# A change to a kernel

A Trainium2 kernel in raw Bass. Each change is traced through the code before it is run; then its result is given, and at the end why.

## The inputs

From the reference program:

~~~python
kernel_name = 'mk_xattn_ffn_d2_seqx_r4_c2a5bc'
~~~

The reference program's inputs, by name, type and shape:

~~~text
x: float32 [2, 1024, 256]
ctx_768: float32 [2, 77, 192]
mask_BxS2_bk0: bool [2, 77]
L0_xattn_ln_x_g: float32 [192]
L0_xattn_ln_x_b: float32 [192]
L0_xattn_ln_l_g: float32 [256]
L0_xattn_ln_l_b: float32 [256]
L0_xattn_qn_g: float32 [64]
L0_xattn_kn_g: float32 [64]
L0_xattn_Wq: float32 [256, 256]
L0_xattn_Wkv: float32 [512, 192]
L0_xattn_Wlkv: float32 [512, 256]
L0_xattn_Wo: float32 [256, 256]
L0_xattn_bo: float32 [256]
L0_ffn_W1: float32 [1024, 256]
L0_ffn_b1: float32 [1024]
L0_ffn_W2: float32 [256, 1024]
L0_ffn_b2: float32 [256]
L0_ffn_scale: float32 []
L1_xattn_Wq: float32 [256, 512]
L1_xattn_Wk: float32 [192, 512]
L1_xattn_Wv: float32 [192, 512]
L1_xattn_Wo: float32 [512, 256]
L1_xattn_bo: float32 [256]
L1_ffn_router_w: float32 [8, 256]
L1_ffn_w1: float32 [8, 256, 1024]
L1_ffn_b1: float32 [8, 1024]
L1_ffn_w2: float32 [8, 1024, 256]
L1_ffn_b2: float32 [8, 256]
~~~

## The kernel

This version passes the check below. Parts that the changes do not touch are left out, as marked.

~~~python
from contextlib import ExitStack
import concourse.bass as bass
from concourse import mybir
F32 = mybir.dt.float32
F32R = mybir.dt.float32r
BF16 = mybir.dt.bfloat16
I32 = mybir.dt.int32
U32 = mybir.dt.uint32
U8 = mybir.dt.uint8
ALU = mybir.AluOpType
ACT = mybir.ActivationFunctionType
AX = mybir.AxisListType
B, S, D, DC, SC = 2, 1024, 256, 192, 77
NT = B * S // 128
# ... lines 15 to 18 left out
NE = 8
CAP = 257
NEG = -1.0e30
# ... lines 22 to 28 stand in the diff
SIDE_RATE = (1.0, 1.4, 1.4, 1.0, 1.0, 1.0, 1.0, 1.0)
def f(ap):
    return ap.bitcast(F32)
def merge(main, *sides):
    owed = [0.0] * len(sides)
    for _ in main:
        for i, (side, per) in enumerate(sides):
            owed[i] += per
            while owed[i] >= 1.0:
                owed[i] -= 1.0
                next(side, None)
def both(*streams):
    for s_ in streams:
        yield from s_
def spaced(*streams):
    for s_ in streams:
        yield from s_
        yield
def drain(*streams):
    for s_ in both(*streams):
        pass
def steps(stream, n):
    for _ in range(n):
        next(stream, None)
def idle(n):
    for _ in range(n):
# ... lines 55 to 65 stand in the diff
            return root.enter_context(nc.semaphore(name))
        ps = root.enter_context(nc.psum_tensor("ps", [128, 8, 512], F32))
        bank = [ps[:, i, :] for i in range(8)]
# ... lines 69 to 142 left out
        HALVES = [(wqk, wqk_in, slice(0, 256)), (wv, wv_in, slice(0, 256)), (wqk, wqk_in, slice(256, 512)), (wo, wo_in, slice(0, 256))]
# ... lines 144 to 165 left out
        xf = s3("xf", [128, 2, 512])
        yr = s3("yr", [128, 4, D])
# ... lines 168 to 176 left out
        yr2 = s3("yr2", [128, 4, D])
        xf2 = s3("xf2", [128, 2, 512])
# ... lines 179 to 181 left out
        sC = Arena(sc_at)
        sc = sC("sc", [128, NT, NE])
        ss = sC("ss", [128, 2, NT])
        tri = sC("tri", [128, 2, 128], BF16)
        same = sC("same", [128, 128], BF16)
        ones = sC("ones", [128, 128])
        io = sC("io", [128, 128], I32)
        cj = sC("cj", [128, 10], I32)
# ... lines 190 to 196 stand in the diff
        sW = Arena(wr_at)
        wr = [sW(f"wr{j}", [128, 2048]) for j in range(2)]
        scb = sc[:, :, :].rearrange("p (b t) e -> p b t e", b=B)
        s4 = Arena(R0.at)
        mk = s4("mk", [128, 2, 128])
        mkb = s4("mkb", [128, 3, NT, NE], BF16)
# ... lines 203 to 205 left out
        pos = s4("pos", [128, NT, NE])
# ... lines 207 to 209 left out
        oh = [s4(f"oh{b}", [128, 8, 128], BF16) for b in range(B)]
        bv = [s4(f"bv{i}", [128, NT, 3, 5], BF16) for i in range(2)]
        idx = s4("idx", [128, NE, 5], U32)
        gate = s4("gate", [128, NE, 5])
# ... lines 214 to 217 left out
        he = [s4(f"he{i}", [128, 8, 516], F32R) for i in range(2)]
        het = [s4(f"het{i}", [128, 516]) for i in range(2)]
        ye = [s4(f"ye{i}", [128, 5, D]) for i in range(2)]
# ... lines 221 to 231 stand in the diff
        d_ln = sem("d_ln")
        d_wqk = sem("d_wqk")
        d_wv = sem("d_wv")
# ... lines 235 to 240 left out
        d_lrow = [sem(f"d_lrow{b}") for b in range(B)]
# ... lines 242 to 244 left out
        d_yd = sem("d_yd")
# ... lines 246 to 268 left out
        g_vals = sem("g_vals")
# ... lines 270 to 292 left out
        p_rT = sem("p_rT")
        p_rl = sem("p_rl")
        p_repT = sem("p_repT")
        p_sel = sem("p_sel")
        p_ix = sem("p_ix")
# ... lines 298 to 329 left out
        v_rnd = sem("v_rnd")
# ... lines 331 to 334 left out
        v_sc = sem("v_sc")
        v_rep = sem("v_rep")
        v_sel = sem("v_sel")
# ... lines 338 to 343 stand in the diff
        v_wh = sem("v_wh")
        v_ye = sem("v_ye")
# ... lines 346 to 364 left out
        a_xf = sem("a_xf")
# ... lines 366 to 374 left out
        def tensor_program(pe):
            busy = [None] * 8
# ... lines 377 to 379 left out
            def clear(b):
                if busy[b]:
                    pe.wait_ge(*busy[b])
                    busy[b] = None
# ... lines 384 to 646 left out
            def values_out(banks):
                for b in range(B):
# ... lines 649 to 662 left out
                    for j, c0 in enumerate((0, 2, 4)):
# ... lines 664 to 667 left out
                        for c in range(c0, min(c0 + 2, 5)):
                            M = 128 if c < 4 else 104
# ... lines 670 to 682 left out
            def scores(n):
# ... lines 684 to 691 left out
                for u in range(2):
                    w_ = slice(308 * u, 308 * u + 308)
# ... lines 694 to 697 left out
            def product(n):
                b, T, m = n // 8, PT1[n % 2], 1 + n % 2
                K = [128, 128, 128, 128, 104]
                clear(m)
                pe.wait_ge(v_pT, n + 1)
                if n == 0:
                    pe.wait_ge(v_vw, 6)
                three(bank[m][:, 0:256], [((T[0][0:K[c], c, :], T[1][0:K[c], c, :]),
                                           (VW[0][0:K[c], b, c, :], VW[1][0:K[c], b, c, :])) for c in range(5)]).then_inc(p_pv, 1)
                busy[m] = (v_x1, n + 1)
            def attention1(g):
                if g == 0:
                    scores(0)
                    warm(7, 12)
                    scores(1)
                    warm(7, 7)
                    yield
                    yield
                for t in range(4):
                    n = 4 * g + t
                    if n + 2 < NT:
                        scores(n + 2)
                    yield
                    clear(6)
                    clear(7)
                    pe.wait_ge(g_pb, n + 1)
                    o = ps[:, 6:8, :].rearrange("p u n -> p (u n)")
                    for c in range(5):
                        op = pe.transpose(o[:, 128 * c:128 * c + 128], Pb[n % 3][:, 128 * c:128 * c + 128], ident[:, :])
                    op.then_inc(p_pT, 1)
                    busy[6] = busy[7] = (v_pT, n + 1)
                    yield
                    if n:
                        product(n - 1)
                        yield
                    yield
                if g == 3:
                    product(NT - 1)
            def route_norm(r):
                yield from idle(3)
            def route_pick(r, turn, lb, rb):
                t0, n = ROUTE[r]
                pe.wait_ge(a_z, 4 + r + 1)
# ... lines 741 to 758 stand in the diff
                if r == 0:
                    pe.wait_ge(d_rt, 48)
                pe.wait_ge(a_xf, turns(r))
                for t in range(n):
                    for k in range(2):
                        op = pe.matmul(bank[lb][:, 8 * t:8 * t + 8], turned(r, k, t), rw[:, k, :], start=k == 0, stop=k == 1)
                op.then_inc(p_rl, 1)
                busy[lb] = (v_lg, r + 1)
                yield
                yield
                if r >= 2:
                    clear(rb)
                    pe.wait_ge(v_rep, r + 1)
                    for i in range(n):
                        op = pe.transpose(bank[rb][:, 128 * i:128 * i + 128],
                                          rep[:, (t0 + i) % 8, :, :, :].rearrange("p r b e -> p (r b e)"), ident[:, :])
                    op.then_inc(p_repT, 1)
                    busy[rb] = (a_scT, r - 1)
                yield
# ... lines 778 to 833 left out
            sd = both(sd, queries(0, q_))
# ... lines 835 to 838 left out
            merge(attention1(0), (sd, 0.6))
            drain(sd)
            for g in range(1, 3):
                qs = queries(g + 1, q_)
# ... lines 843 to 851 stand in the diff
                    warm(1, 12)
                pe.wait_ge(v_sel, n + 1)
# ... lines 854 to 859 left out
            def prefix(m, src):
# ... lines 861 to 879 left out
            for m in (4, 5, 6):
                busy[m] = (v_sel, 11 + 4)
            def index(ex, lead=7, apart=3):
                yield from idle(lead)
                for b in range(B):
                    if b:
                        yield from idle(apart)
                    if b == 0:
                        clear(2)
                    pe.wait_ge(v_oh, 2 * ex + b + 1)
                    for t in range(8):
                        op = pe.matmul(bank[2][:, 15 * b:15 * b + 15], oh[b][:, t, :],
                                       bv[ex % 2][:, 8 * b + t, :, :].rearrange("p s v -> p (s v)"), start=t == 0, stop=t == 7)
                    op.then_inc(p_ix, 1)
                    yield
                busy[2] = (v_gate, ex + 1)
                yield
            def gathered(ex):
                g = gt[ex % 2]
                n = 0
                for c, ss_ in ((0, (0, 1, 4)), (1, (2, 3))):
                    for k in range(2):
                        m = 2 + k
                        clear(m)
# ... lines 904 to 912 left out
            def rows_out(ex, k0, banks):
                for b_, ss_ in banks:
                    clear(b_)
                    for i, s in enumerate(ss_):
                        c0, M = COLS[s]
                        for dc in range(2):
                            op = pe.transpose(bank[b_][0:M, 256 * i + 128 * dc:256 * i + 128 * dc + 128], yT[:, dc, c0:c0 + M],
                                              ident[:, :])
                    op.then_inc(p_yT, 1)
# ... lines 922 to 928 stand in the diff
                gT = GT[ex % 2]
                bk, cs = 4 + 2 * (m % 2) + c, slice(258 * c, 258 * c + 258)
                clear(bk)
                w_ = [slice(1024 * k + 128 * m, 1024 * k + 128 * m + 128) for k in range(2)]
                op = three(bank[bk][:, 0:258], [((wh1[0][:, w_[k]], wh1[1][:, w_[k]]), (gT[0][:, k, cs], gT[1][:, k, cs]))
                                                for k in range(2)])
                busy[bk] = (a_g, 32 + 8 * ex + m + 1)
# ... lines 936 to 995 left out
        def vector_program(v):
            made = {"st": 0}
            def step(op):
                op.then_inc(v_st, 1)
                made["st"] += 1
            def settle():
                v.wait_ge(v_st, made["st"])
            def norm(k, src, n0, n, P=128, twice=False):
# ... lines 1004 to 1015 left out
                v.tensor_scalar(rs[0:P, n0:n0 + n], mv[0:P, n0:n0 + n, 1], scale, eps, ALU.mult, ALU.add).then_inc(v_var, 1)
# ... lines 1017 to 1037 left out
            def split(g):
                for k in range(2):
# ... lines 1040 to 1045 left out
                    v.tensor_tensor(lo, tsp[k][:, :], f(hi), ALU.subtract).then_inc(v_xt, 1)
                    yield
            def ctx(b):
# ... lines 1049 to 1055 left out
                v.tensor_tensor(zc, zc, gc[:, 1, :], ALU.add).then_inc(v_cz, 1)
# ... lines 1057 to 1070 left out
            def proj(b, p, with_v):
# ... lines 1072 to 1078 left out
                def normed(gi):
                    v.wait_ge(g_rq, 4 * P + 2 * gi + 2)
                    if gi == 0 and P:
                        v.wait_ge(p_ht, 8 * P)
                    v.tensor_tensor(qkn[:, 4 * gi:4 * gi + 4, :, :, :].rearrange("p t h a d -> p (t h) a d"),
                                    qkr[gi][:, :, :].rearrange("p t (h d) -> p (t h) d", d=DH).unsqueeze(2).to_broadcast([128, 16, 2, DH]),
                                    ssq[:, 2, gi, :].unsqueeze(2).unsqueeze(3).to_broadcast([128, 16, 2, DH]),
                                    ALU.mult).then_inc(v_qkn, 1)
# ... lines 1087 to 1098 left out
            def head(b, h, pick):
                H, n = 4 * b + h, 0
                for gi in range(2):
# ... lines 1102 to 1105 left out
                    v.tensor_tensor(QB[0:64, h, c], bank[m][0:64, :], f(QA[0:64, h, c]), ALU.subtract).then_inc(v_qb, 1)
# ... lines 1107 to 1176 left out
            def lnf_centre(g):
# ... lines 1178 to 1187 left out
                if g % 2 == 0:
# ... lines 1189 to 1192 left out
                    v.tensor_tensor(yl, yb[0][0:17, 0, :], f(yh), ALU.subtract).then_inc(v_lr, 1)
# ... lines 1194 to 1202 left out
            def lower(call, k, half_, m):
                hi, lo = (xt[j][:, k, 512 * half_:512 * half_ + 512] for j in range(2))
                v.wait_ge(a_xt, 2 * (call - 4) + k + 1)
                v.tensor_tensor(lo, bank[m], f(hi), ALU.subtract).then_inc(v_xt, 1)
            def w1_lora(b, pick):
                for n in range(4):
# ... lines 1209 to 1218 left out
                    v.scalar_tensor_tensor(tsp[1 - n % 2][:, :], bank[pick(n)], scl[:, 0:1], w1[:, k, 512 * a:512 * a + 512],
                                           ALU.mult, ALU.add).then_inc(v_we, 1)
# ... lines 1221 to 1245 left out
            def ffn1(g):
                H = hT[g % 2]
                for m in range(8):
# ... lines 1249 to 1253 left out
                    if m % 2 == 0:
                        v.wait_ge(a_hT, rounded(False, g, m))
                        v.tensor_tensor(H[1][:, m, :], htmp[m % 3][:, :], f(H[0][:, m, :]), ALU.subtract).then_inc(v_hT, 1)
                    yield
            def ffn2(g, banks):
                for t in range(4):
# ... lines 1260 to 1264 left out
                    v.tensor_tensor(xs, bank[banks[t % 2]][:, 0:256], xs, ALU.add).then_inc(v_y, 1)
# ... lines 1266 to 1268 left out
            def keys_values(pick):
# ... lines 1270 to 1277 left out
                for n in range(8):
# ... lines 1279 to 1281 left out
                    v.tensor_tensor(WK[1][:, b, k, c], bank[pick(n)][:, 0:308], f(WK[0][:, b, k, c]), ALU.subtract).then_inc(v_wk, 1)
                    yield
            def values_out(banks):
# ... lines 1285 to 1287 left out
                for b in range(B):
# ... lines 1289 to 1294 left out
                    for j, c0 in enumerate((0, 2, 4)):
                        n, M = min(c0 + 2, 5) - c0, 128 if c0 < 4 else 104
                        v.wait_ge(a_vw, 3 * b + j + 1)
                        v.tensor_tensor(VW[1][0:M, b, c0:c0 + n, :],
                                        bank[banks[(1 + j) % 2]][0:M, 0:256 * n].rearrange("p (c n) -> p c n", c=n),
                                        f(VW[0][0:M, b, c0:c0 + n, :]), ALU.subtract).then_inc(v_vw, 1)
                        yield
            def moments(n0, n):
# ... lines 1303 to 1308 left out
                v.tensor_scalar(rs[:, n0:n0 + n], mv[:, n0:n0 + n, 1], 1.0, 1e-5, ALU.mult, ALU.add).then_inc(v_var, 1)
# ... lines 1310 to 1316 left out
            def scores(n):
# ... lines 1318 to 1324 left out
                v.tensor_tensor(Pb[n % 3][:, 0:616].rearrange("p (u h s) -> p u h s", u=2, h=4), pin,
                                sv.unsqueeze(3).to_broadcast([128, 2, 4, SC]), ALU.subtract).then_inc(v_sub, 1)
            def normed(n):
                v.wait_ge(a_exp, 144 + n + 1)
                step(v.tensor_reduce(sm[:, n % 3, 1, :], Pb[n % 3][:, 0:616].rearrange("p (h s) -> p h s", h=H1), AX.X, ALU.add))
                settle()
                v.reciprocal(sm[:, n % 3, 2, :], sm[:, n % 3, 1, :]).then_inc(v_rec, 1)
            def product(n):
                v.wait_ge(p_pv, 144 + n + 1)
                if n % 4 == 0:
                    v.wait_ge(a_z, n // 4 + 1)
                v.tensor_tensor(x[:, n, :], bank[1 + n % 2][:, 0:256], x[:, n, :], ALU.add).then_inc(v_x1, 1)
                v.wait_ge(v_x1, n + 1)
                step(v.bn_stats(stats[:, n, :], x[:, n, :]))
            def attention1(g):
                if g == 0:
                    scores(0)
                    scores(1)
                    yield
                    normed(0)
                    normed(1)
                    yield
                src = ps[:, 6:8, :].rearrange("p u n -> p (u n)")[:, 0:640].rearrange("p (c n) -> p c n", c=5)
                for t in range(4):
                    n = 4 * g + t
                    if n + 2 < NT:
                        scores(n + 2)
                    yield
# ... lines 1353 to 1364 stand in the diff
                t0, n = ROUTE[r]
# ... lines 1366 to 1384 stand in the diff
                wide = ss[:, 0, ts].unsqueeze(2).to_broadcast([128, n, NE])
                v.wait_ge(p_rl, r + 1)
                step(v.tensor_reduce(ss[:, 0, ts], lv, AX.X, ALU.max))
                settle()
                v.tensor_tensor(ls, lv, wide, ALU.subtract).then_inc(v_lg, 1)
                yield
                v.wait_ge(a_el, r + 1)
                step(v.tensor_reduce(ss[:, 1, ts], ls, AX.X, ALU.add))
                settle()
                step(v.reciprocal(ss[:, 0, ts], ss[:, 1, ts]))
                settle()
                v.tensor_tensor(s4_, ls, wide, ALU.mult).then_inc(v_sc, 1)
                v.wait_ge(v_sc, r + 1)
                v.tensor_copy(rep[:, t0 % 8:t0 % 8 + n, :, t0 // 8, :],
                              s4_.unsqueeze(2).to_broadcast([128, n, 8, NE])).then_inc(v_rep, 1)
                yield
# ... lines 1401 to 1469 left out
            sd, ns_ = both(sd, queries(0, q_)), both(idle(2), norm_n(2))
# ... lines 1471 to 1473 left out
            sd, cs_ = queries(1, q_), constants()
            merge(attention1(0), (sd, 0.6), (cs_, 0.5))
# ... lines 1476 to 1487 stand in the diff
            step(v.tensor_copy(dj[:, 9:10], cj[:, 9:10]))
            settle()
# ... lines 1490 to 1494 left out
            for n in range(10):
# ... lines 1496 to 1502 left out
                v.scalar_tensor_tensor(C_, bank[6][:, 0:1].bitcast(I32), 27 - 3 * n, Q_, ALU.logical_shift_left,
                                       ALU.bitwise_xor).then_inc(v_rnd, 1)
                v.wait_ge(v_rnd, n + 1)
# ... lines 1506 to 1523 left out
            v.tensor_tensor(mkb[:, 2], mkb[:, 2], mkb[:, 0], ALU.add).then_inc(v_sel, 1)
# ... lines 1525 to 1527 left out
            v.tensor_scalar(posf, posf, 1.0, None, ALU.subtract).then_inc(v_sel, 1)
# ... lines 1529 to 1532 left out
            v.tensor_tensor(blk[:, :, :, 1], past[:, :, :], blk[:, :, :, 2], ALU.subtract)
            v.tensor_scalar(blk[:, :, :, 0], past[:, :, :], -1.0, 1.0, ALU.mult, ALU.add)
            step(v.scalar_tensor_tensor(place[:, :, :], past[:, :, :], -128.0, pos[:, :, :], ALU.mult, ALU.add))
            settle()
            for b in range(B):
                ts = slice(8 * b, 8 * b + 8)
                op = v.scalar_tensor_tensor(place[:, ts, :], blk[:, ts, :, 2], b - 128.0, place[:, ts, :], ALU.mult, ALU.add)
# ... lines 1540 to 1546 stand in the diff
                v.tensor_tensor(bv[ex % 2][:, :, :, :], vals[:, :, ex, 0:5].unsqueeze(2).to_broadcast([128, NT, 3, 5]),
                                blk[:, :, ex, :].unsqueeze(3).to_broadcast([128, NT, 3, 5]), ALU.mult)
                for b in range(B):
                    ts = slice(8 * b, 8 * b + 8)
                    if ex:
                        v.wait_ge(p_ix, 2 * (ex - 1) + b + 1)
                    v.tensor_tensor(oh[b][:, :, :], slots[:, :].unsqueeze(1).to_broadcast([128, 8, 128]),
# ... lines 1554 to 1564 stand in the diff
                yield
            def gathered(ex):
                gT = GT[ex % 2]
                for n in range(4):
                    c, k = divmod(n, 2)
                    w_ = 258 if c == 0 else 256
                    cs = slice(258 * c, 258 * c + w_)
                    v.wait_ge(a_gT, 4 * ex + n + 1)
                    v.tensor_tensor(gT[1][:, k, cs], bank[2 + k][:, 0:w_], f(gT[0][:, k, cs]), ALU.subtract).then_inc(v_gT, 1)
                    yield
            def rows_out(ex, banks):
                if ex >= 2 and banks[0][0] == 6:
                    v.wait_ge(d_scat, 80 * (ex - 1))
                v.wait_ge(v_gate, ex + 1)
                for n, (b_, ss_) in enumerate(banks):
                    v.wait_ge(p_yT, 3 * ex + {6: 1, 7: 2, 0: 3}[b_])
                    for i, s in enumerate(ss_):
                        M = COLS[s][1]
# ... lines 1583 to 1588 left out
            for ex in range(NE):
                side_ = both(gathered(ex + 1) if ex + 1 < NE else idle(0), index(ex + 2) if ex + 2 < NE else idle(0))
                for m in range(8):
# ... lines 1592 to 1599 left out
                    v.tensor_tensor(he[1][:, m, :], het[m % 2][:, :], f(he[0][:, m, :]), ALU.subtract).then_inc(v_he, 1)
                    next(second, None)
                for n_ in range(4):
                    next(side_, None)
                    next(side_, None)
                    if n_ == 0 and ex + 1 < NE:
                        v.wait_ge(a_wh, 2 + 6 * ex + 1)
                        v.tensor_tensor(wh1[1][:, 0:1024], wr[0][:, 0:1024], f(wh1[0][:, 0:1024]), ALU.subtract).then_inc(v_wh, 1)
# ... lines 1608 to 1612 left out
                if ex + 1 < NE:
                    w2n, c = wh2[(ex + 1) % 2], slice(1024, 2048)
                    v.wait_ge(a_wh, 2 + 6 * ex + 6)
                    v.tensor_tensor(w2n[1][:, c], wr[1][:, c], f(w2n[0][:, c]), ALU.subtract).then_inc(v_wh, 1)
            rows_out(NE - 1, ((0, (2, 3)),))
        def scalar_program(a):
# ... lines 1619 to 1621 left out
            def copy(dst, src, scale=1.0):
                return a.activation(dst, src, ACT.Copy, scale=scale)
# ... lines 1624 to 1633 left out
            def ctx(b, m):
# ... lines 1635 to 1638 left out
                copy(ctxT[0:64, 1, 0:SC], bank[m][0:64, 128:128 + SC]).then_inc(a_cT, 1)
# ... lines 1640 to 1644 left out
                copy(VA[b][0:SC, 8, :, 0:64], bank[m][0:SC, 256:512].rearrange("p (h d) -> p h d", h=H0)).then_inc(a_vc, 1)
                yield
                yield
            def proj(b, p, pick, with_v):
                P, n = 2 * b + p, 0
                for gi in range(2):
                    for t in range(4):
# ... lines 1652 to 1661 left out
                        if with_v:
# ... lines 1663 to 1666 left out
                            copy(VA[b][:, i, :, 0:64], bank[m][:, 0:256].rearrange("p (h d) -> p h d", h=H0)).then_inc(a_v, 1)
                        yield
                    yield
            def values(pick):
                for i in range(8):
                    a.wait_ge(p_v, i + 1)
                    copy(VA[0][:, i, :, 0:64], bank[pick(i)][:, 0:256].rearrange("p (h d) -> p h d", h=H0)).then_inc(a_v, 1)
                    yield
            def head(b, h, pick):
                H, n = 4 * b + h, 0
                for gi in range(2):
# ... lines 1678 to 1683 left out
                    copy(QA[:, h, c], bank[m]).then_inc(a_qa, 1)
# ... lines 1685 to 1691 left out
                    copy(KB[0:64, h, c], bank[m][0:64, :], gg[0:64, 2:3]).then_inc(a_kb, 1)
# ... lines 1693 to 1696 left out
            def outputs(b, tiles, pick):
                for qt in tiles:
# ... lines 1699 to 1702 left out
                    copy(OT[0][n % 2][:, :], bank[pick(0)][:, 0:256]).then_inc(a_oh, 1)
# ... lines 1704 to 1717 left out
            def upper(call, k, half_, m):
                a.wait_ge(p_xt, 2 * call + k + 1)
                copy(xt[0][:, k, 512 * half_:512 * half_ + 512], bank[m]).then_inc(a_xt, 1)
# ... lines 1721 to 1729 left out
            def w1_lora(b):
                for n in range(4):
# ... lines 1732 to 1735 left out
                    copy(w1e[0][:, k, c], tsp[1 - n % 2][:, :]).then_inc(a_we, 1)
                    yield
            def w2_lora(b, gaps=(1, 0, 1, 0)):
                for k in range(2):
                    for r in (1, 3):
# ... lines 1741 to 1745 left out
                        copy(w2e[0][:, kt - 2:kt + 1:2, :], tsp[r // 2][:, :].rearrange("p (r n) -> p r n", r=2)).then_inc(a_w2e, 1)
                        yield
            def ffn1(g, banks):
                H = hT[g % 2]
                for m in range(8):
# ... lines 1751 to 1759 left out
                    if m not in ROUND_V[g]:
                        a.wait_ge(a_g, 8 * g + m + 1)
                        copy(H[0][:, m, :], htmp[m % 3][:, :]).then_inc(a_hT, 1)
                    yield
            def keys_values(pick):
                yield from idle(6)
                a.wait_ge(g_hT, 16)
                for n in range(8):
                    b, k, c = n // 4, n // 2 % 2, slice(308 * (n % 2), 308 * (n % 2) + 308)
                    a.wait_ge(p_wk, n + 1)
                    copy(WK[0][:, b, k, c], bank[pick(n)][:, 0:308]).then_inc(a_wk, 1)
# ... lines 1771 to 1802 left out
            def attention1(g):
                if g == 0:
                    exps(0)
                    exps(1)
                    yield
                    yield
                src = ps[:, 6:8, :].rearrange("p u n -> p (u n)")[:, 0:640].rearrange("p (c n) -> p c n", c=5)
                for t in range(4):
                    n = 4 * g + t
                    yield
                    a.wait_ge(p_pT, n + 1)
                    if n >= 2:
                        a.wait_ge(p_pv, 144 + n - 1)
                    copy(PT1[n % 2][0][:, :, :], src).then_inc(a_pT, 1)
                    if n + 2 < NT:
                        exps(n + 2)
                    yield
                    if n:
                        yield
                    yield
            def route_norm(r):
# ... lines 1824 to 1852 stand in the diff
                ls = lg[:, t0:t0 + n, :]
                a.wait_ge(v_lg, r + 1)
                a.activation(ls, ls, ACT.Exp).then_inc(a_el, 1)
                yield
                if r >= 2:
                    c = 128 * (t0 - 8)
                    a.wait_ge(p_repT, r - 1)
                    copy(scT[:, c:c + 128 * n], bank[rb][:, 0:128 * n]).then_inc(a_scT, 1)
                yield
            two = lambda n: n % 2
            def upper_weights(i):
                w_, w_in, c = HALVES[i]
                copy(w_[0][:, :, c], w_in[:, :, c]).then_inc(a_whi, 1)
# ... lines 1866 to 1910 left out
            sd, vw_ = both(sd, queries(0, q_)), values_out((1, 2))
# ... lines 1912 to 1914 left out
            merge(attention1(0), (sd, 0.6), (ns_, 0.8))
            drain(sd, ns_)
            for g in range(1, 3):
                qs = queries(g + 1, q_)
                ns_ = norm_n(3) if g == 1 else idle(0)
# ... lines 1920 to 1928 stand in the diff
                    w_ = 258 if c == 0 else 256
                    a.wait_ge(p_gT, 4 * ex + n + 1)
                    if ex >= 2 and n == 0:
                        a.wait_ge(p_h, 32 + 8 * (ex - 2) + 8)
                    copy(GT[ex % 2][0][:, k, 258 * c:258 * c + w_], bank[2 + k][:, 0:w_]).then_inc(a_gT, 1)
                    yield
            a.wait_ge(d_yd, 80)
            a.wait_ge(v_rep, 5)
            for j, w_ in enumerate((wh1, wh2[0])):
                a.wait_ge(d_we[j], 16)
                copy(w_[0][:, :], wr[j][:, :]).then_inc(a_wh, 1)
            drain(gathered(0))
            for ex in range(NE):
                side_ = gathered(ex + 1) if ex + 1 < NE else idle(0)
                for m in range(8):
# ... lines 1944 to 1952 left out
                    if m % 4 != 3:
# ... lines 1954 to 1956 left out
                        copy(he[0][:, m, :], het[m % 2][:, :]).then_inc(a_he, 1)
                for s in range(4):
                    next(side_, None)
                    next(side_, None)
                    if ex + 1 < NE and s < 3:
# ... lines 1962 to 1969 left out
                        for i in range(2):
                            if s == 0:
                                c = slice(1024 * i, 1024 * i + 1024)
                                copy(wh1[0][:, c], wr[0][:, c]).then_inc(a_wh, 1)
                            else:
                                c = slice(1024 * (s - 1) + 512 * i, 1024 * (s - 1) + 512 * i + 512)
                                copy(w2n[:, c], wr[1][:, c]).then_inc(a_wh, 1)
# ... lines 1977 to 1985 left out
        def gpsimd_program(g_):
            made = {"st": 0}
            def step(op):
                op.then_inc(g_st, 1)
                made["st"] += 1
            def settle():
                g_.wait_ge(g_st, made["st"])
# ... lines 1993 to 1995 left out
            def add_bias(g):
                g_.wait_ge(v_z, g + 1)
                g_.tensor_tensor(x[:, 4 * g:4 * g + 4, :], x[:, 4 * g:4 * g + 4, :],
                                 row0[:, :].unsqueeze(1).to_broadcast([128, 4, D]), ALU.add).then_inc(g_bo, 1)
            def add_row(g):
                g_.tensor_tensor(x[:, 4 * g:4 * g + 4, :], x[:, 4 * g:4 * g + 4, :],
                                 row2[:, :].unsqueeze(1).to_broadcast([128, 4, D]), ALU.add).then_inc(g_row, 1)
# ... lines 2003 to 2022 left out
            def w1_lora(b):
                for n in range(4):
                    k, c = n // 2, slice(512 * (n % 2), 512 * (n % 2) + 512)
                    g_.wait_ge(a_we, 4 * b + n + 1)
                    g_.tensor_tensor(w1e[1][:, k, c], tsp[1 - n % 2][:, :], f(w1e[0][:, k, c]), ALU.subtract).then_inc(g_w1e, 1)
            def w2_lora(b):
                for k in range(2):
                    yield
                    for r in (1, 3):
                        w_ = slice(2 * r + k - 2, 2 * r + k + 1, 2)
                        g_.wait_ge(a_w2e, 4 * b + 2 * k + r // 2 + 1)
                        g_.tensor_tensor(w2e[1][:, w_, :], tsp[r // 2][:, :].rearrange("p (r n) -> p r n", r=2), f(w2e[0][:, w_, :]),
                                         ALU.subtract).then_inc(g_w2e, 1)
                        yield
            def ffn1(g):
                H = hT[g % 2]
                for m in range(8):
                    if m % 2:
# ... lines 2041 to 2044 left out
                        g_.tensor_tensor(H[1][:, m, :], htmp[m % 3][:, :], f(H[0][:, m, :]), ALU.subtract).then_inc(g_hT, 1)
# ... lines 2046 to 2053 left out
            def normed(n):
                pbh = Pb[n % 3][:, 0:616].rearrange("p (h s) -> p h s", h=H1)
                g_.wait_ge(v_rec, n + 1)
                g_.tensor_tensor(pbh, pbh, sm[:, n % 3, 2, :].unsqueeze(2).to_broadcast([128, H1, SC]), ALU.mult).then_inc(g_pb, 1)
            def attention1(g):
                if g == 0:
                    yield
                    normed(0)
                    normed(1)
                    yield
                for t in range(4):
                    n = 4 * g + t
                    yield
                    yield
                    if n:
                        yield
                    if n + 2 < NT:
                        normed(n + 2)
                    yield
            def constants():
# ... lines 2074 to 2092 left out
                step(g_.iota(io[:, :], [[128, NT], [0, NE]], base=0, channel_multiplier=0))
                settle()
                step(g_.tensor_copy(vals[:, :, :, 0].rearrange("p t e -> p (t e)"), io[:, :]))
                settle()
                step(g_.iota(io[:, :], [[0, 128]], base=0, channel_multiplier=1))
                settle()
                step(g_.tensor_copy(vals[:, :, :, 1].rearrange("p t e -> p (t e)"), io[:, :]))
# ... lines 2100 to 2125 stand in the diff
            g_.memset(one[:, SC:128], 0.0).then_inc(g_one, 1)
            g_.wait_ge(g_one, 1)
            g_.memset(one[:, 0:SC], 1.0).then_inc(g_one, 1)
# ... lines 2129 to 2140 left out
            def lower_weights(i):
                w_, w_in, c = HALVES[i]
                g_.wait_ge(a_whi, i + 1)
                g_.tensor_tensor(w_[1][:, :, c], w_in[:, :, c], f(w_[0][:, :, c]), ALU.subtract).then_inc(g_wlo, 1)
# ... lines 2145 to 2211 left out
                step(g_.memset(pb[:, 616:640], 0.0))
            drain(norm_n(3))
            cs_ = constants()
# ... lines 2215 to 2226 stand in the diff
                op = g_.memset(f(gT[:, :, 514:516]), 0.0)
            for g in gt:
                op = g_.memset(g[:, 4, :], 0.0)
            op.then_inc(g_gz, 1)
            for j, w_ in enumerate((wh1, wh2[0])):
                for i in range(4):
                    c = slice(512 * i, 512 * i + 512)
                    g_.wait_ge(v_rnd, 4 * j + i + 1)
                    if i == 0:
# ... lines 2236 to 2241 stand in the diff
            g_.wait_ge(d_out, 80)
            def scatter(ex, k):
                s_ = LEAVE[k]
                M = COLS[s_][1]
# ... lines 2246 to 2248 left out
                g_.indirect_dma_start(out, bass.IndirectOffsetOnAxis(ap=idx[0:M, ex, s_:s_ + 1], axis=0),
                                      ye[ex % 2][0:M, s_, :], None, compute_op=ALU.add).then_inc(d_scat, 16)
            for ex in range(NE):
                if ex + 1 < NE:
                    c = slice(1024, 2048)
                    g_.wait_ge(a_wh, 2 + 6 * ex + 2)
                    g_.tensor_tensor(wh1[1][:, c], wr[0][:, c], f(wh1[0][:, c]), ALU.subtract).then_inc(g_wh, 1)
# ... lines 2256 to 2258 left out
                if ex + 1 < NE:
                    w2n = wh2[(ex + 1) % 2]
                    for i in range(2):
                        c = slice(512 * i, 512 * i + 512)
                        g_.wait_ge(a_wh, 2 + 6 * ex + 2 + i + 1)
                        g_.tensor_tensor(w2n[1][:, c], wr[1][:, c], f(w2n[0][:, c]), ALU.subtract).then_inc(g_wh, 1)
# ... lines 2265 to 2272 left out
        def sync_program(sp):
# ... lines 2274 to 2350 left out
            for j in range(2):
                fetch_w(0, j)
# ... lines 2353 to 2359 stand in the diff
            for j in range(2):
                sp.wait_ge(a_wh, j + 1)
# ... lines 2362 to 2383 left out
    I = {k: np.asarray(v) for k, v in inputs.items()}
# ... lines 2385 to 2426 left out
~~~

## The check

Each version is built for the chip and then run in the instruction-level simulator with its race detector on. The run must end, and the outputs must be finite and agree with the reference within bounds. A version can fail by a data race, a semaphore race, a deadlock, NaN or inf, wrong values, a read of memory that it has not written, or a refusal by the build. The simulator fills memory that was never written with NaN and refuses most reads of bytes that still belong to an earlier tile.

## Change 1, to the kernel above

~~~diff
--- before.py
+++ after.py
@@ -22,7 +22,7 @@
 SIZE = {F32: 4, F32R: 4, I32: 4, U32: 4, BF16: 2, U8: 1}
 HEADS = [(b, h) for b in range(B) for h in range(H0)]
 COLS = [(0, 128), (128, 128), (258, 128), (386, 128), (256, 2)]
-ROUTE = [(0, 4), (4, 4), (8, 4), (12, 2), (14, 2)]
+ROUTE = [(0, 4), (4, 4), (8, 3), (11, 3), (14, 2)]
 LEAVE = (0, 1, 4, 2, 3)
 MAX_AT = (4, 6, 7, 9, 10, 12, 13, 15)
 ROUND_V = ((1, 5), (1, 5), (1, 5), (1, 5))
@@ -55,11 +55,10 @@
         yield
 def rounded(on_v, g, m):
     return sum((m_ in ROUND_V[g_]) == on_v for g_ in range(g + 1) for m_ in range(8 if g_ < g else m + 1))
-def last_routes(p2, n4, p3, p4):
-    drain(n4)
-    for stream in (p2, p2, p3, p4, p3, p3, p4, p4, p2, p3, p3, p4, p4):
+def some(stream, n):
+    for _ in range(n):
         next(stream, None)
-    drain(p2, p3, p4)
+        yield
 def build(nc, A, out, y_dram):
     with ExitStack() as root:
         def sem(name):
@@ -190,7 +189,7 @@
         dj = sC("dj", [128, 13], I32)
         slots = sC("slots", [128, 128], BF16)
         vals = sC("vals", [128, NT, NE, 6], BF16)
-        gres = sC("gres", [128, 2, 4, NE])
+        gres = sC("gres", [128, 2, 8, NE])
         rep = sC("rep", [128, 8, 8, B, NE])
         scT = sC("scT", [128, 1024])
         assert sC.at <= wr_at
@@ -221,11 +220,11 @@
         yT = s4("yT", [128, 2, 516])
         assert s4.at <= sc_at
         def normed_tile(r, i):
-            return yr[:, i, :] if r < 3 else yr2[:, 2 * (r - 3) + i, :]
+            return yr2[:, i, :] if r == 3 else yr[:, i, :]
         def turned(r, k, i):
-            return xf[:, k, 128 * i:128 * i + 128] if r < 3 else xf2[:, k, 256 * (r - 3) + 128 * i:256 * (r - 3) + 128 * i + 128]
+            return (xf2 if r == 3 else xf)[:, k, 128 * i:128 * i + 128]
         def turns(r):
-            return 2 * r + 2 if r < 3 else r + 4
+            return 2 * r + 2 if r < 4 else 9
         yd = y_dram.rearrange("(t p) d -> p t d", p=128)
         od = out.rearrange("(t p) d -> p t d", p=128)
         d_x = [sem(f"d_x{g}") for g in range(4)]
@@ -338,6 +337,7 @@
         v_cnd = sem("v_cnd")
         v_oh = sem("v_oh")
         v_idx = sem("v_idx")
+        v_ix0 = sem("v_ix0")
         v_gate = sem("v_gate")
         v_gT = sem("v_gT")
         v_he = sem("v_he")
@@ -741,18 +741,18 @@
                 pe.wait_ge(v_z, 8 + r + 1)
                 for k in range(2):
                     m = turn[k % len(turn)]
-                    c0 = 0 if r < 3 else 256 * k
-                    if r < 3 or k == 0:
+                    c0 = 0 if r < 4 else 256 * k
+                    if r < 4 or k == 0:
                         clear(m)
                     for t in range(n):
                         op = pe.transpose(bank[m][:, c0 + 128 * t:c0 + 128 * t + 128],
                                           normed_tile(r, t)[:, 128 * k:128 * k + 128], ident[:, :])
-                    if r < 3 or k:
+                    if r < 4 or k:
                         op.then_inc(p_rT, 1)
-                        busy[m] = (a_xf, turns(r) - 1 + k if r < 3 else turns(r))
-                    if r < 3:
-                        yield
-                if r >= 3:
+                        busy[m] = (a_xf, turns(r) - 1 + k if r < 4 else turns(r))
+                    if r < 4:
+                        yield
+                if r == 4:
                     yield
                     yield
                 clear(lb)
@@ -843,9 +843,15 @@
                 rs_ = both(idle(6 if g == 1 else 3), route_norm(g - 1), idle(3 if g == 1 else 6), route_pick(g - 1, (0,), 0, 0))
                 merge(attention1(g), (qs, 0.6), (rs_, 1.0))
                 drain(qs, rs_)
-            rs_ = both(idle(3), route_norm(2), idle(8), route_pick(2, (0, 3), 0, 3))
-            merge(attention1(3), (rs_, 1.0), (both(idle(12), route_norm(3)), 1.0))
-            last_routes(rs_, route_norm(4), route_pick(3, (4,), 7, 4), route_pick(4, (5,), 6, 5))
+            p2, p3, p4 = route_pick(2, (0, 3), 0, 3), route_pick(3, (4, 5), 7, 4), route_pick(4, (1,), 6, 5)
+            merge(attention1(3), (both(idle(6), some(p2, 2)), 1.0))
+            steps(p3, 2)
+            steps(p2, 1)
+            steps(p3, 1)
+            steps(p4, 2)
+            steps(p2, 2)
+            steps(p4, 1)
+            drain(p3, p4, p2)
             clear(6)
             for n in range(10):
                 if n >= 6:
@@ -922,7 +928,7 @@
                     k0 += len(ss_)
                     busy[b_] = (v_ye, 5 * ex + k0)
             warm(1, 30)
-            pe.wait_ge(g_vals, 5)
+            pe.wait_ge(g_vals, 3)
             drain(index(0))
             warm(1, 46)
             def first_layer(ex, m, c):
@@ -1353,12 +1359,21 @@
                     v.wait_ge(a_pT, n + 1)
                     v.tensor_tensor(PT1[n % 2][1][:, :, :], src, f(PT1[n % 2][0][:, :, :]), ALU.subtract).then_inc(v_pT, 1)
                     yield
+                    if n == NT - 3:
+                        normed(n + 2)
+                        yield
+                        yield
+                        continue
+                    if n == NT - 2:
+                        product(n - 2)
+                        yield
                     if n:
                         product(n - 1)
                         yield
                     if n + 2 < NT:
                         normed(n + 2)
-                    yield
+                    if n != NT - 2:
+                        yield
                 if g == 3:
                     product(NT - 1)
             def route_norm(r):
@@ -1366,19 +1381,20 @@
                 moments(t0, n)
                 yield
                 v.wait_ge(g_rstd, NORM["r", r])
-                if 0 < r < 3:
-                    v.wait_ge(p_rT, 2 * r)
-                    v.wait_ge(d_yd, 16 * r)
+                if r in (1, 2, 4):
+                    v.wait_ge(p_rT, 2 * min(r, 3))
+                    v.wait_ge(d_yd, 16 * min(r, 3))
                 for i in range(1, n, 2):
                     op = centred(normed_tile(r, i), x[:, t0 + i, :], t0 + i)
-                    if i == n - 1:
+                    if i + 2 >= n:
                         op.then_inc(v_z, 1)
                     yield
-                if n == 2:
+                if n < 4:
                     yield
             def route_pick(r, lb):
                 t0, n = ROUTE[r]
-                yield from idle(3)
+                if r < 2:
+                    yield from idle(3)
                 ts = slice(t0, t0 + n)
                 lv = bank[lb][:, 0:8 * n].rearrange("p (t e) -> p t e", t=n)
                 ls, s4_ = lg[:, ts, :], sc[:, ts, :]
@@ -1476,12 +1492,15 @@
             drain(sd, cs_)
             for g in range(1, 3):
                 qs = queries(g + 1, q_)
-                rs_ = both(idle(6 if g == 1 else 3), route_norm(g - 1), idle(3 if g == 1 else 6), route_pick(g - 1, 0))
+                rs_ = both(idle(6 if g == 1 else 2), route_norm(g - 1), idle(3 if g == 1 else 7), route_pick(g - 1, 0))
                 merge(attention1(g), (qs, 0.6), (rs_, 1.0))
                 drain(qs, rs_)
-            rs_ = both(idle(3), route_norm(2), idle(8), route_pick(2, 0))
-            merge(attention1(3), (rs_, 1.0), (both(idle(12), route_norm(3)), 1.0))
-            last_routes(rs_, route_norm(4), route_pick(3, 7), route_pick(4, 6))
+            p2, p3, p4 = route_pick(2, 0), route_pick(3, 7), route_pick(4, 6)
+            merge(attention1(3), (both(idle(1), route_norm(2)), 1.0), (both(idle(12), route_norm(3)), 1.0))
+            drain(route_norm(4))
+            steps(p2, 1)
+            steps(p3, 1)
+            drain(p2, p3, p4)
             C_, Q_ = (cnd[:, i:i + 1] for i in range(2))
             v.wait_ge(v_con, 2)
             v.tensor_tensor(dj[:, 0:9], cj[:, 0:9], cj[:, 1:10], ALU.bitwise_xor)
@@ -1540,7 +1559,7 @@
             step(op)
             settle()
             v.wait_ge(g_con, 8)
-            v.wait_ge(g_vals, 5)
+            v.wait_ge(g_vals, 3)
             def index(ex, after=7):
                 if ex >= 2:
                     v.wait_ge(p_ix, 2 * (ex - 2) + 2)
@@ -1554,11 +1573,18 @@
                                     place[:, ts, ex].unsqueeze(2).to_broadcast([128, 8, 128]), ALU.is_equal).then_inc(v_oh, 1)
                     yield
                 yield from idle(after)
-                v.wait_ge(p_ix, 2 * ex + 2)
                 w_ = bank[2][:, 0:30].rearrange("p (b s v) -> p b s v", b=B, s=3)
                 to_i, to_g = (a_[:, ex, 0:4].rearrange("p (b s) -> p b s", b=B) for a_ in (idx, gate))
+                if ex == 0:
+                    v.wait_ge(p_ix, 1)
+                    with nc.allow_low_precision(reason="small integers"):
+                        v.tensor_reduce(to_i[:, 0], w_[:, 0, 0:2, 0:2], AX.X, ALU.add).then_inc(v_ix0, 1)
+                v.wait_ge(p_ix, 2 * ex + 2)
                 with nc.allow_low_precision(reason="small integers"):
-                    v.tensor_reduce(to_i, w_[:, :, 0:2, 0:2], AX.X, ALU.add)
+                    if ex:
+                        v.tensor_reduce(to_i, w_[:, :, 0:2, 0:2], AX.X, ALU.add)
+                    else:
+                        v.tensor_reduce(to_i[:, 1], w_[:, 1, 0:2, 0:2], AX.X, ALU.add)
                     v.tensor_reduce(idx[0:2, ex, 4:5], w_[0:2, :, 2, 0:2], AX.XY, ALU.add).then_inc(v_idx, 1)
                 v.tensor_reduce(to_g, w_[:, :, 0:2, 2:5], AX.X, ALU.add)
                 v.tensor_reduce(gate[0:2, ex, 4:5], w_[0:2, :, 2, 2:5], AX.XY, ALU.add).then_inc(v_gate, 1)
@@ -1824,29 +1850,29 @@
                 t0, n = ROUTE[r]
                 yield
                 a.wait_ge(g_nmr, 4 + r + 1)
-                if 0 < r < 3:
-                    a.wait_ge(p_rT, 2 * r)
-                    a.wait_ge(d_yd, 16 * r)
+                if r in (1, 2, 4):
+                    a.wait_ge(p_rT, 2 * min(r, 3))
+                    a.wait_ge(d_yd, 16 * min(r, 3))
                 for i in range(0, n, 2):
                     op = normal(normed_tile(r, i), t0 + i)
-                    if i == n - 2:
+                    if i + 2 >= n:
                         op.then_inc(a_z, 1)
                     yield
                 if n == 2:
                     yield
             def route_pick(r, turn, rb):
                 t0, n = ROUTE[r]
-                if r < 3:
+                if r < 4:
                     for k in range(2):
                         a.wait_ge(p_rT, 2 * r + k + 1)
-                        if r and k == 0:
+                        if 0 < r < 3 and k == 0:
                             a.wait_ge(p_rl, r)
-                        copy(xf[:, k, :], bank[turn[k % len(turn)]]).then_inc(a_xf, 1)
+                        copy((xf2 if r == 3 else xf)[:, k, 0:128 * n], bank[turn[k % len(turn)]][:, 0:128 * n]).then_inc(a_xf, 1)
                         yield
                 else:
                     a.wait_ge(p_rT, turns(r))
-                    copy(xf2[:, :, 256 * (r - 3):256 * (r - 3) + 256],
-                         bank[turn[0]].rearrange("p (k n) -> p k n", k=2)).then_inc(a_xf, 1)
+                    a.wait_ge(p_rl, 3)
+                    copy(xf[:, :, 0:256], bank[turn[0]].rearrange("p (k n) -> p k n", k=2)).then_inc(a_xf, 1)
                     yield
                     yield
                 yield
@@ -1920,9 +1946,16 @@
                 rs_ = both(idle(8 if g == 1 else 5), route_norm(g - 1), idle(1 if g == 1 else 4), route_pick(g - 1, (0,), 0))
                 merge(attention1(g), (qs, 0.6), (ns_, 0.8), (rs_, 1.0))
                 drain(qs, ns_, rs_)
-            rs_ = both(idle(5), route_norm(2), idle(6), route_pick(2, (0, 3), 3))
-            merge(attention1(3), (rs_, 1.0), (both(idle(12), route_norm(3)), 1.0))
-            last_routes(rs_, route_norm(4), route_pick(3, (4,), 4), route_pick(4, (5,), 5))
+            p2, p3, p4 = route_pick(2, (0, 3), 3), route_pick(3, (4, 5), 4), route_pick(4, (1,), 5)
+            merge(attention1(3), (both(idle(1), route_norm(2), idle(5), some(p2, 2)), 1.0), (both(idle(13), route_norm(3)), 1.0))
+            steps(p3, 2)
+            drain(route_norm(4))
+            steps(p2, 2)
+            steps(p4, 1)
+            steps(p3, 2)
+            steps(p2, 1)
+            steps(p4, 3)
+            drain(p3, p4, p2)
             def gathered(ex):
                 for n in range(4):
                     c, k = divmod(n, 2)
@@ -2100,26 +2133,32 @@
             def route_norm(r):
                 both_factors(("r", r), *ROUTE[r])
                 yield from idle(3)
-            def route_pick(r):
-                t0, n = ROUTE[r]
-                yield from idle(4)
+            def thirds(t0, n):
                 ts = slice(t0, t0 + n)
                 s4_, g0, g1 = sc[:, ts, :], gres[:, 0, 0:n], gres[:, 1, 0:n]
+                step(g_.tensor_copy(vals[:, ts, :, 2], s4_))
+                settle()
+                step(g_.tensor_tensor(g0, s4_, vals[:, ts, :, 2], ALU.subtract))
+                settle()
+                step(g_.tensor_copy(vals[:, ts, :, 3], g0))
+                settle()
+                step(g_.tensor_tensor(g1, g0, vals[:, ts, :, 3], ALU.subtract))
+                settle()
+                g_.tensor_copy(vals[:, ts, :, 4], g1).then_inc(g_vals, 1)
+            def route_pick(r):
+                yield from idle(4)
                 g_.wait_ge(v_sc, r + 1)
-                step(g_.tensor_copy(vals[:, ts, :, 2], s4_))
-                settle()
-                step(g_.tensor_tensor(g0, s4_, vals[:, ts, :, 2], ALU.subtract))
-                settle()
-                step(g_.tensor_copy(vals[:, ts, :, 3], g0))
-                settle()
-                step(g_.tensor_tensor(g1, g0, vals[:, ts, :, 3], ALU.subtract))
-                settle()
-                g_.tensor_copy(vals[:, ts, :, 4], g1).then_inc(g_vals, 1)
+                thirds(*ROUTE[r])
                 yield
             def gather(ex):
-                g_.wait_ge(v_idx, ex + 1)
+                if ex:
+                    g_.wait_ge(v_idx, ex + 1)
+                else:
+                    g_.wait_ge(v_ix0, 1)
                 for c, ss_ in ((0, (0, 1, 4)), (1, (2, 3))):
                     for s in ss_:
+                        if ex == 0 and s == 4:
+                            g_.wait_ge(v_idx, 1)
                         M = COLS[s][1]
                         g_.indirect_dma_start(gt[ex % 2][0:M, s, :], None, y_dram,
                                               bass.IndirectOffsetOnAxis(ap=idx[0:M, ex, s:s + 1], axis=0)).then_inc(d_gat[ex % 2][c], 16)
@@ -2215,12 +2254,11 @@
             merge(attention1(0), (cs_, 0.5))
             drain(cs_)
             for g in range(1, 3):
-                rs_ = both(idle(6 if g == 1 else 3), route_norm(g - 1), idle(3 if g == 1 else 6), route_pick(g - 1))
+                rs_ = both(idle(6 if g == 1 else 2), route_norm(g - 1), idle(3 if g == 1 else 7), route_pick(g - 1))
                 merge(attention1(g), (rs_, 1.0))
                 drain(rs_)
-            rs_ = both(idle(3), route_norm(2), idle(8), route_pick(2))
-            merge(attention1(3), (rs_, 1.0), (both(idle(12), route_norm(3)), 1.0))
-            last_routes(rs_, route_norm(4), route_pick(3), route_pick(4))
+            merge(attention1(3), (both(idle(1), route_norm(2)), 1.0), (both(idle(12), route_norm(3)), 1.0))
+            drain(route_norm(4))
             g_.wait_ge(d_yd, 80)
             g_.wait_ge(p_rl, 5)
             for gT in (*GT[0], *GT[1]):
@@ -2236,6 +2274,9 @@
                         g_.wait_ge(a_wh, j + 1)
                     op = g_.tensor_tensor(w_[1][:, c], wr[j][:, c], f(w_[0][:, c]), ALU.subtract)
                 op.then_inc(g_wh, 1)
+            g_.wait_ge(v_sc, 5)
+            g_.wait_ge(v_rnd, 9)
+            thirds(8, 8)
             g_.wait_ge(g_gz, 1)
             gather(0)
             gather(1)
@@ -2353,7 +2394,7 @@
             for r, (t0, n) in enumerate(ROUTE):
                 sp.wait_ge(a_z, 4 + r + 1)
                 sp.wait_ge(v_z, 8 + r + 1)
-                src = yr[:, :, :] if r < 3 else yr2[:, 2 * (r - 3):2 * (r - 3) + 2, :]
+                src = (yr2 if r == 3 else yr)[:, 0:n, :]
                 sp.dma_start(yd[:, t0:t0 + n, :], src).then_inc(d_yd, 16)
                 sp.dma_start(od[:, t0:t0 + n, :], x[:, t0:t0 + n, :]).then_inc(d_out, 16)
             sp.wait_ge(p_rl, 5)
~~~

### Trace

1. Hunks in order.
- `ROUTE` becomes (8,3), (11,3), (14,2) for r=2,3,4.
- `last_routes` goes; `some` comes.
- `gres` grows to 8 tiles, 256 bytes more per partition.
- `normed_tile`, `turned`, `turns`: r=4 now reuses `yr` and `xf`; r=3 has `yr2` and `xf2`.
- New semaphore `v_ix0`.
- Tensor `route_pick`: the two-bank form now covers r<4. The tail is reordered: banks (0,3), (4,5), (1,), logits 0, 7, 6, `rep` banks 3, 4, 5.
- Tensor and vector: `g_vals` wait 5 becomes 3.
- Vector `attention1`: product(12) moves from n=13 to n=14. `route_norm` gains waits at r=4.
- Vector `index`: for ex=0, half b=0 of bank 2 is reduced early.
- Scalar: mirrored `route_norm` and `route_pick`, new tail.
- Gpsimd: `thirds(8, 8)` replaces three per-route splits; gather(0) starts on `v_ix0`.
- Sync: the DMA source follows the new buffers.

2. Route shapes. Tiles 8-10, 11-13 and 14-15 cover 8..15. `rep` slots `t0 % 8` are 0-2, 3-5, 6-7, all in half 1. `scT` columns start at 0, 384, 768 and end at 1024. Scalar `range(0, 3, 2)` gives i=0,2, and `i + 2 >= n` holds only at 2. Vector gives i=1, where 3>=3 holds. So `a_z` and `v_z` each rise once per route.

3. Counts. `p_rT` rises by 2 for r=0..3 and by 1 for r=4, reaching 9. Scalar waits on 7 and 8 for r=3 and `turns(4)` = 9. `a_xf` likewise ends at 9. `busy[4] = (a_xf, 7)` and `busy[5] = (a_xf, 8)` match the two copies.

4. Does the reordered tail deadlock?
- Tensor: r=2 transposes at main yields 7 and 8, r=3 transposes, r=2 logits (`p_rl` 3), r=3 logits (4), r=4 transposes, r=2 `rep`, r=4 logits (5), then r=3 and r=4 `rep`. `p_repT` rises in route order.
- Scalar: r=2 copies at yields 10 and 11, r=3 copies, norm 4, exp 2, r=4 copy, exp 3, `scT` 2, exp 4, then `scT` 3 and 4. Its r=4 copy waits `p_rT` 9 and `p_rl` 3; the tensor engine issues both before needing `a_xf` 9.
- Vector: `v_lg` 3, 4, then finishes r=2, r=3 and r=4. `a_el` 3 comes from exp 2, which needs `v_lg` 3 only.

No cycle shows.

5. Deferred product(12). The vector engine reaches n=14 after `a_pT` 15, and scalar for that needs `p_pv` 144+13, which is product(12) on the tensor engine. Tensor product(14) clears bank 1 on `v_x1` 13, issued by the vector engine at n=14 after `v_pT` 15. Product(14) also needs only `v_pT` 15. Vector yields remain 4 per tile, so norm 3 starts at yield 13, after product(13) at yield 12.

6. Buffer reuse at r=4. `p_rT` 6 protects the tensor read of `yr`; `p_rl` 3 protects `xf`. The DMA read of `yr` for r=2 rests on `v.wait_ge(d_yd, 16 * min(r, 3))`, that is 48. Can r=3's increments meet it? Sync issues r=3's `yd` DMA at `a_z` 8 and `v_z` 12 and never waits for r=2's DMA. Vector route_norm(3) precedes route_norm(4), so two DMAs can be in flight on `d_yd`, able to reach 64. The Trainium skill's DMA page says that with two DMAs on one semaphore, early engine completions of the later can fill the count for the earlier. Formerly r=2 waited for 32 before its own DMA could be issued, and r=3 and r=4 did not wait. This one stays open: a weak wait, though both DMAs sit on one queue and r=2's normally lands long before.

7. `thirds(8, 8)`. `g_.wait_ge(v_sc, 5)` covers all of `sc` for 8..15. `gres[:, 0, 0:8]` fits the new size. `g_vals` totals 1+1+1 = 3, matching both waits. `g_.wait_ge(v_rnd, 9)` is met by the ten rounds, which come before the vector engine's `g_vals` wait. No cycle in the printed lines.

8. Early gather. `to_i[:, 0]` is `idx[:, 0, 0:2]`, written before `v_ix0`; slots 0 and 1 read only those. Slot 4 waits for `v_idx` 1, and slots 2 and 3 follow it on the same engine. Output [128, 2] matches the reduced input, and low precision is allowed there. The index data are written before they are read.

9. Early reduction against bank 2. The tensor engine writes `bank[2][:, 15 * b:15 * b + 15]` for b=0, increments `p_ix` to 1, then for b=1 waits only on `pe.wait_ge(v_oh, 2 * ex + b + 1)`, which is `v_oh` 2, and writes columns 15..29 of the same bank in 8 matmuls. `clear(2)` runs only at b=0, and `idle` emits nothing.
The vector engine, in order: `oh[0]` (`v_oh` 1), `oh[1]` (`v_oh` 2), then `v.wait_ge(p_ix, 1)` and a reduction of `w_[:, 0, 0:2, 0:2]` from bank 2. Does anything hold the b=1 matmuls until this read ends? `v_ix0` is waited on only by gpsimd. Does anything hold the read until those matmuls end? `p_ix` 1 is the first half; the wait for 2 comes after the read.
So the completion of `oh[1]` releases the matmuls while the vector engine goes straight on to the reduction. Columns are disjoint, yet all partitions and the bank are shared. The Trainium skill's PSUM page says that a TensorE write and a VectorE read on one bank and quadrant collide even at disjoint columns, and that hardware does not arbitrate. The old code read only after `p_ix` 2, when both halves were done; for ex>0 that wait still comes first.

10. Remaining places. The sync sources `yr[:, 0:n, :]` and `yr2[:, 0:n, :]` match `normed_tile`. Bank 6 for the bits is cleared on `v_lg` 5. Bank 7's logits clear on `v_pT` 16. These hold.

11. Weighing. Step 9 is unordered on every schedule, and the completion of `oh[1]` releases the matmuls while the vector engine goes straight on to the reduction, so overlap is nearly unavoidable. Step 6 comes earlier in program order but needs r=2's DMA to lag behind r=3's, and whether it is reported depends on how one queue's completions are ordered. The forecast is a PSUM bank conflict on bank 2 between the vector reduction and the b=1 index matmuls, with the `d_yd` wait as second candidate.

Verdict before the run: it fails with a data race (chance of passing: 12 in 100).

### Result

The version failed with a semaphore race.

~~~text
SemaphoreRace: DVE (I-8389) waits for semaphore $121 d_yd >= 48, which can be met by SP (I-412) (incremented it to 48) and also by SP (I-416) (incremented it to 64): on hardware the wait may pass after either.
~~~

## Trying a fix

Step 6 found this fault. `d_yd >= 48` is the r=4 wait, `16 * min(r, 3)`; SP I-412 is r=2's `yd` store and I-416 is r=3's. Nothing orders the second store after the first one's completion. A wait between them in sync supplies that order for both the vector and the scalar waiter.

~~~diff
--- before.py
+++ after.py
@@ -2395,4 +2395,6 @@
                 sp.wait_ge(a_z, 4 + r + 1)
                 sp.wait_ge(v_z, 8 + r + 1)
+                if r == 3:
+                    sp.wait_ge(d_yd, 48)
                 src = (yr2 if r == 3 else yr)[:, 0:n, :]
                 sp.dma_start(yd[:, t0:t0 + n, :], src).then_inc(d_yd, 16)
~~~

The store that raises `d_yd` to 64 is now issued only after 48, so both r=4 waits are safe. The store that reaches 80 still follows them through `a_z` 9 and `v_z` 13. The new wait depends only on stores already issued, so it adds no cycle and no count changes. The risk left is step 9's shared bank 2: its columns are disjoint, so a check by bytes passes it, while a check by banks would now report it. Chance of passing: 76 in 100.

The patched version failed with a data race.

~~~text
PsumBankConflict: PSUM bank conflict (core 0): PE WRITE(ps) and the earlier DVE READ(ps) both use PSUM bank 2, partitions 0-31, and nothing orders them: the earlier instruction is DVE instruction #815 and engine PE is only synchronized with DVE instructions through #814. Two engines may not access one 2048-byte PSUM bank within the same 32-partition quadrant at the same time, reads included and whether or not their bytes overlap (here partitions 0-127 on DVE and 0-127 on PE): the bank is one single-ported RAM per partition and the hardware does not arbitrate. On trn2 the NEFF runs to completion and NRT reports TRAINIUM_NC_ERROR_TYPE_PSUM_COLLISION (NRT_EXEC_COMPLETED_WITH_ERR, code 1004), a colliding read can return corrupted data and a colliding Activation or DVE write is mostly dropped; measured for every pairing of a PE write, an Activation read or write and a DVE read or write in one block, clean across quadrants and across banks. Order the two with a semaphore wait, or put them on different banks. (neuron-cc's scheduler fences such pairs, in a pass concourse does not run; Tile s
~~~

### A second try, on top of the first

The first try's fault is gone; the one it hid shows, and it is step 9's. The message, cut at its end, pairs a PE write with DVE read #815 on bank 2 and says PE is synchronized only through #814. By the code, #814 is likely the `oh[1]` compare that raises `v_oh` to 2, and #815 the reduction that change 1 added for `to_i[:, 0]`. It waits for `p_ix` 1, while the b=1 matmuls into columns 15 to 29 wait only for `v_oh` 2, so both may run at once. The matmuls must wait for that reduction, whose completion raises `v_ix0`. Making the reduction wait for `p_ix` 2 instead would undo the early read, so the wait belongs on the tensor engine, for ex=0 and b=1 only; later experts still read after both halves.

~~~diff
--- before.py
+++ after.py
@@ -894,4 +894,6 @@
                         clear(2)
                     pe.wait_ge(v_oh, 2 * ex + b + 1)
+                    if ex == 0 and b:
+                        pe.wait_ge(v_ix0, 1)
                     for t in range(8):
                         op = pe.matmul(bank[2][:, 15 * b:15 * b + 15], oh[b][:, t, :],
~~~

The b=1 matmuls now follow the early read of bank 2, and the second reduction still follows them through `p_ix` 2. No cycle arises: that read needs only `p_ix` 1, raised by the b=0 matmuls, and vector issues both `oh` compares first. `v_ix0` rises once, to 1, so gpsimd and tensor can both wait on it. The tail banks 0, 1 and 3 to 7 are guarded by `clear`. What remains is a later fault, not yet reached, in the early gather. Chance of passing: 87 in 100.

The patched version passed the check.

The run confirms that the two waits together pass the check; the patched version was not run on a chip. The patch cures both faults and keeps the early gather. It gives up the overlap of the b=1 matmuls with the early reduction, which a second bank for b=1 could keep, and it holds r=3's `yd` and `out` stores until r=2's `yd` store has landed.

## Why change 1 failed

A count of completions names no DMA, so a wait is safe only if any further increment is ordered after it or after those it counts. The Trainium skill's DMA page says that completion is not FIFO per issuing engine and that a later DMA's early increments can fill the count. On a chip, r=4 could then overwrite `yr` tiles still being read for r=2 (not run). Before the change, the waits under `if 0 < r < 3` passed before the DMA that could overshoot them was issued.

The second rule is the PSUM page's: a TensorE write and a VectorE read may not meet in one bank and quadrant, even at disjoint columns. Before the change, the Vector engine read bank 2 only once both halves of `p_ix` had been counted.

The trace in hindsight. Step 6 traced the exact semaphore and values of the fault that step 11 then ranked second. It softened the finding with "both DMAs sit on one queue and r=2's normally lands long before", and step 11 left the report to "how one queue's completions are ordered". Usual timing orders nothing, and the DMA page it had already cited warns against trusting such a count. The wait also stands earlier in the program than `index(0)`, so it was reported first.

Step 6 noted that r=2 had waited for 32 before its own DMA, so it had the lost order in hand and did not draw the conclusion.

Step 9 was right as well: with the first fault mended, the next run reported its conflict on bank 2. The slip lay in ranking two real faults by how likely an overlap seemed, when each lacked an order and the earlier one stops the run.

To carry over. When a change adds a wait on a DMA semaphore shared by successive DMAs, check that the DMA which would raise the count past the awaited value cannot be issued until the wait, or the earlier DMA's full count, has been met. Being on one queue does not supply that order. When a change moves a PSUM read earlier, check also that each other engine's access to that bank and quadrant is ordered against it, whatever the columns.
